# A change to a kernel

A Trainium2 kernel in Tile. Each change is traced through the code before it is run; then its result is given, and at the end why.

## The kernel

This version passes the check below. Parts that the changes do not touch are left out, as marked.

~~~python
import heapq
import itertools
from collections import defaultdict
from contextlib import ExitStack
import concourse.bass as bass
import concourse.tile as tile
from concourse import mybir
from concourse.masks import make_identity
from concourse._compat import with_exitstack
F32 = mybir.dt.float32
BF16 = mybir.dt.bfloat16
U8 = mybir.dt.uint8
I32 = mybir.dt.int32
AF = mybir.ActivationFunctionType
ALU = mybir.AluOpType
AX = mybir.AxisListType
PSUM = bass.MemoryType.PSUM
P = 128
MASKED = -(2.0**100)
START = 3.0e38
EPS = 1e-5
H2 = 8
GAT_HIGH, GAT_LOW = 2.0**45, 2.0**-45
INV_HIGH, INV_LOW = 2.0**80, 2.0**-90
def rows(w):
    return w.rearrange("(k p) f -> p k f", p=P)
def flat(a):
    return a.rearrange("f o -> (f o)")
def one_row(v):
    return v.rearrange("(o f) -> o f", o=1)
def general_path(tc, x, adj, l0_w, l0_a, l1_w, l1_a, w_qkv, ln1_g, ln1_b, ln2_g, ln2_b, w1, b1, w2, b2, l3_w, l3_a, out):
    nc = tc.nc
    B, N, C = x.shape
    NT, KC, HALF = N // P, C // P, 512
    NH, TH = N // HALF, HALF // P
    D2 = C // H2
    SCALE2 = 1.0 / float(D2) ** 0.5
    H3, _, HS3 = l3_w.shape
    with ExitStack() as ctx:
        const = ctx.enter_context(tc.tile_pool(name="g_const", bufs=1))
        state = ctx.enter_context(tc.tile_pool(name="g_state", bufs=1))
        work = ctx.enter_context(tc.tile_pool(name="g_work", bufs=2))
        small = ctx.enter_context(tc.tile_pool(name="g_small", bufs=2))
        ps_sc = ctx.enter_context(tc.tile_pool(name="g_ps_sc", bufs=2, space=PSUM))
        ps_tp = ctx.enter_context(tc.tile_pool(name="g_ps_tp", bufs=2, space=PSUM))
        ps_mm = ctx.enter_context(tc.tile_pool(name="g_ps_mm", bufs=2, space=PSUM))
        ident = const.tile([P, P], F32, name="g_ident")
        make_identity(nc, ident)
        minus_half = const.tile([P, NT], F32, name="g_minus_half")
        nc.vector.memset(minus_half, -0.5)
        def spread(v, name):
            t = const.tile([P, v.shape[0]], F32, name=name)
            nc.scalar.dma_start(out=t, in_=one_row(v).to_broadcast([P, v.shape[0]]))
            return t
        def gat_weights(w_heads, a1s, a2s, name):
            heads = len(w_heads)
            hs = C // heads
            wx = const.tile([P, KC, C + heads], F32, name=f"{name}_wx")
            wd = const.tile([P, KC, heads], F32, name=f"{name}_wd")
            for h in range(heads):
                nc.scalar.dma_start(out=wx[:, :, h * hs : (h + 1) * hs], in_=rows(w_heads[h]))
            for h in range(heads):
                for a, to in ((a1s[h], wx[:, :, C + h]), (a2s[h], wd[:, :, h])):
                    ab = work.tile([P, hs], F32, tag="ab", name="g_ab")
                    nc.scalar.dma_start(out=ab, in_=one_row(a).to_broadcast([P, hs]))
                    for k in range(KC):
                        scr = work.tile([P, hs], F32, tag="ab", name="g_scr")
                        nc.vector.scalar_tensor_tensor(
                            scr, wx[:, k, h * hs : (h + 1) * hs], 1.0, ab, ALU.mult, ALU.mult,
                            accum_out=to[:, k : k + 1],
                        )
            return wx, wd
# ... lines 73 to 78 left out
        mask_nz = const.tile([P, NT, N], BF16, name="g_mask_nz")
        mask_pos = const.tile([P, NT, N], BF16, name="g_mask_pos")
        for t in range(NT):
            at = work.tile([P, N], I32, tag="u", name="g_at")
# ... lines 83 to 85 left out
        qkv_sb = const.tile([P, KC, 3 * C], F32, name="g_qkv")
        nc.scalar.dma_start(out=qkv_sb, in_=rows(w_qkv))
        w1_sb = const.tile([P, KC, C], F32, name="g_w1")
        nc.scalar.dma_start(out=w1_sb, in_=rows(w1))
        w2_sb = const.tile([P, KC, C], F32, name="g_w2")
        nc.scalar.dma_start(out=w2_sb, in_=rows(w2))
        b1_sb = const.tile([P, KC, 1], F32, name="g_b1")
        nc.scalar.dma_start(out=b1_sb, in_=b1.rearrange("(k p o) -> p k o", p=P, o=1))
        g1_sb, be1_sb = spread(ln1_g, "g_g1"), spread(ln1_b, "g_be1")
        g2_sb, be2_sb = spread(ln2_g, "g_g2"), spread(ln2_b, "g_be2")
        b2_sb = spread(b2, "g_b2")
        def norm_stats(src):
            stats = small.tile([P, NT, 2], F32, tag="stats", name="g_stats")
            for t in range(NT):
                st = small.tile([P, 6], F32, tag="bn", name="g_st")
                nc.vector.bn_stats(st, src[:, t, :])
                nc.vector.bn_aggr(stats[:, t, :], st)
            r = small.tile([P, NT], F32, tag="rstd", name="g_rstd")
            nc.gpsimd.tensor_scalar(r, stats[:, :, 1], EPS, None, ALU.add)
            nc.gpsimd.tensor_tensor(r, r, minus_half, ALU.pow)
            return stats, r
        def transpose_rows(src, dst, t, func):
            tp = ps_tp.tile([P, KC, P], F32, tag="tp", name="g_tp")
            for k in range(KC):
                nc.tensor.transpose(tp[:, k, :], src[:, k * P : (k + 1) * P], ident)
            nc.scalar.activation(dst[:, :, t * P : (t + 1) * P], tp, func)
        def project(dst, lhsT, rhs):
            for k in range(KC):
                nc.tensor.matmul(dst, lhsT=lhsT[:, k, :], rhs=rhs[:, k, :], start=(k == 0), stop=(k == KC - 1))
        def layer_of(xb, layer):
# ... lines 116 to 123 left out
            hT = state.tile([P, KC, N], F32, tag="hT", name="g_hT")
            y = state.tile([P, NT, C], F32, tag="y", name="g_y")
            for t in range(NT):
                xn = work.tile([P, C], F32, tag="xn", name="g_xn")
# ... lines 128 to 131 left out
            if layer == 2:
                qT = state.tile([P, KC, N], F32, tag="qT", name="g_qT")
                kT = state.tile([P, KC, N], F32, tag="kT", name="g_kT")
                for m in range(2 * KC):
                    for n in range(NH):
                        cols = slice(n * HALF, (n + 1) * HALF)
                        pm = ps_mm.tile([P, HALF], F32, tag="mm", name="g_pm")
                        project(pm, qkv_sb[:, :, m * P : (m + 1) * P], hT[:, :, cols])
                        nc.scalar.copy((qT, kT)[m // KC][:, m % KC, cols], pm)
            v = state.tile([P, NT, C + H3], F32, tag="v", name="g_v")
            for t in range(NT):
                pm = ps_mm.tile([P, HALF], F32, tag="mm", name="g_pm")
                project(pm[:, :width], hT[:, :, t * P : (t + 1) * P], wx)
                nc.scalar.copy(v[:, t, :width], pm[:, :width])
            for h in range(heads):
                if layer != 2:
                    dps = ps_sc.tile([P, N], F32, tag="sc", name="g_dps")
# ... lines 149 to 155 left out
                    dst = work.tile([P, N], F32, tag="dst", name="g_dst")
                    nc.scalar.copy(dst, dps)
                for t in range(NT):
                    u = work.tile([P, N], F32, tag="u", name="g_u")
                    top = small.tile([P, 1], F32, tag="top", name="g_top")
                    neg = small.tile([P, 2], F32, tag="neg", name="g_neg")
                    total = small.tile([P, 1], F32, tag="total", name="g_total")
                    if layer == 2:
                        r0, k = (h * D2) % P, (h * D2) // P
                        sc = ps_sc.tile([P, N], F32, tag="sc", name="g_sc")
# ... lines 166 to 175 left out
                    else:
# ... lines 177 to 180 left out
                        t1 = work.tile([P, N], F32, tag="t1", name="g_t1")
# ... lines 182 to 186 left out
                    pT = work.tile([P, NT, P], F32, tag="pT", name="g_pT")
                    for n in range(NH):
                        tp = ps_tp.tile([P, TH, P], F32, tag="tp", name="g_tpp")
# ... lines 190 to 193 left out
                    av = ps_mm.tile([P, HALF], F32, tag="mm", name="g_av")
                    for j in range(NT):
                        nc.tensor.matmul(av[:, :hs], lhsT=pT[:, j, :], rhs=v[:, j, cols], start=(j == 0), stop=(j == NT - 1))
                    inv = small.tile([P, 1], F32, tag="inv", name="g_inv")
# ... lines 198 to 201 left out
                    else:
                        nc.vector.tensor_scalar(yt, av[:, :hs], inv, None, ALU.mult)
            if layer == 0:
                for t in range(NT):
                    nc.vector.scalar_tensor_tensor(xb[:, t, :], y[:, t, :], 0.0, xb[:, t, :], ALU.max, ALU.add)
            elif layer == 2:
                feed_forward(xb, y)
            else:
                for t in range(NT):
                    e = work.tile([P, C], F32, tag="xn", name="g_e")
                    nc.vector.tensor_scalar(e, y[:, t, :], 0.0, None, ALU.min)
                    nc.scalar.activation(e, e, AF.Exp)
                    nc.vector.scalar_tensor_tensor(e, y[:, t, :], 0.0, e, ALU.max, ALU.add)
                    nc.vector.scalar_tensor_tensor(xb[:, t, :], e, -1.0, xb[:, t, :], ALU.add, ALU.add)
        def feed_forward(xb, y):
            stats, r = norm_stats(y)
            xT = state.tile([P, KC, N], F32, tag="qT", name="g_xT")
            uT = state.tile([P, KC, N], F32, tag="kT", name="g_uT")
            for t in range(NT):
                yt = y[:, t, :]
                nc.vector.scalar_tensor_tensor(yt, yt, stats[:, t, 0:1], g1_sb, ALU.subtract, ALU.mult)
                nc.vector.scalar_tensor_tensor(yt, yt, r[:, t : t + 1], be1_sb, ALU.mult, ALU.add)
                transpose_rows(yt, xT, t, AF.Copy)
                nc.gpsimd.tensor_add(yt, yt, b2_sb)
            for m in range(KC):
                for n in range(NH):
                    cols = slice(n * HALF, (n + 1) * HALF)
                    pm = ps_mm.tile([P, HALF], F32, tag="mm", name="g_pm")
                    project(pm, w1_sb[:, :, m * P : (m + 1) * P], xT[:, :, cols])
                    nc.scalar.activation(uT[:, m, cols], pm, AF.Relu, bias=b1_sb[:, m, :])
            for t in range(NT):
                pm = ps_mm.tile([P, HALF], F32, tag="mm", name="g_pm")
                project(pm[:, :C], uT[:, :, t * P : (t + 1) * P], w2_sb)
                nc.vector.tensor_add(y[:, t, :], y[:, t, :], pm[:, :C])
            stats, r = norm_stats(y)
            for t in range(NT):
                yt, xt = y[:, t, :], xb[:, t, :]
                nc.vector.scalar_tensor_tensor(yt, yt, stats[:, t, 0:1], g2_sb, ALU.subtract, ALU.mult)
                nc.vector.scalar_tensor_tensor(yt, yt, r[:, t : t + 1], be2_sb, ALU.mult, ALU.add)
                nc.gpsimd.tensor_add(xt, xt, yt)
        with tc.For_i(0, B, 1) as b:
            xb = state.tile([P, NT, C], F32, tag="x", name="g_x")
            nc.sync.dma_start(out=xb, in_=x[bass.ds(b, 1)].rearrange("o (t p) c -> p (o t) c", p=P))
            for layer in range(4):
                layer_of(xb, layer)
            nc.sync.dma_start(out=out[bass.ds(b, 1)].rearrange("o (t p) c -> p (o t) c", p=P), in_=xb)
def fast_path(tc, bad, x, adj, l0_w, l0_a, l1_w, l1_a, w_qkv, ln1_g, ln1_b, ln2_g, ln2_b, w1, b1, w2, b2, l3_w, l3_a, out):
    nc = tc.nc
    B, N, C = x.shape
    assert B % 2 == 0 and B > 2
    NT, KC, HALF = N // P, C // P, 512
    NH, TH = N // HALF, HALF // P
    D2 = C // H2
    SCALE2 = 1.0 / float(D2) ** 0.5
    H3, _, HS3 = l3_w.shape
    ALPHA = {0: 0.01, 1: 0.2, 3: 0.2}
    HEADS = {0: 1, 1: 1, 2: H2, 3: H3}
    QUAD = P // D2
    ctx = ExitStack()
    with ctx:
        const = ctx.enter_context(tc.tile_pool(name="const", bufs=1))
        state = ctx.enter_context(tc.tile_pool(name="state", bufs=2))
        work = ctx.enter_context(tc.tile_pool(name="work", bufs=2))
        small = ctx.enter_context(tc.tile_pool(name="small", bufs=2))
        ps_sc = ctx.enter_context(tc.tile_pool(name="ps_sc", bufs=2, space=PSUM))
        ps_acc = ctx.enter_context(tc.tile_pool(name="ps_acc", bufs=2, space=PSUM))
        ps_mm = ctx.enter_context(tc.tile_pool(name="ps_mm", bufs=2, space=PSUM))
        ctx.enter_context(tc.manual_schedule())
        xs = {}
        def load_x(b):
            xs[b] = state.tile([P, NT, C], F32, tag="x", name=f"x{b}", bufs=3)
            nc.sync.dma_start(out=xs[b], in_=x[b].rearrange("(t p) c -> p t c", p=P))
        load_x(0)
        ident = const.tile([P, P], F32, name="ident")
        make_identity(nc, ident)
        ident_b = work.tile([P, P], BF16, tag="o", name="ident_b", bufs=2)
        nc.vector.tensor_copy(ident_b, ident)
        minus_half = const.tile([P, 1], F32, name="minus_half")
        nc.vector.memset(minus_half, -0.5)
        def spread(v, name):
            t = const.tile([P, v.shape[0]], F32, name=name)
            nc.scalar.dma_start(out=t, in_=one_row(v).to_broadcast([P, v.shape[0]]))
            return t
        def gat_weights(w_heads, a1s, a2s, alpha, name):
            heads = len(w_heads)
            hs = C // heads
            wx = const.tile([P, KC, C + 3 * heads], F32, name=f"{name}_wx")
            for h in range(heads):
                nc.scalar.dma_start(out=wx[:, :, h * hs : (h + 1) * hs], in_=rows(w_heads[h]))
            for h in range(heads):
                for a, uses in ((a1s[h], ((0, alpha - 1.0),)), (a2s[h], ((1, 1.0 - alpha), (2, alpha)))):
                    ab = work.tile([P, hs], F32, tag="xn", name="ab", bufs=3)
                    nc.scalar.dma_start(out=ab, in_=one_row(a).to_broadcast([P, hs]))
                    for part, factor in uses:
                        for k in range(KC):
                            col = C + part * heads + h
                            scr = work.tile([P, hs], F32, tag="xn", name="scr", bufs=3)
                            nc.vector.scalar_tensor_tensor(
                                scr, wx[:, k, h * hs : (h + 1) * hs], factor, ab, ALU.mult, ALU.mult,
                                accum_out=wx[:, k, col : col + 1],
                            )
            return wx
        wx0 = gat_weights([l0_w], [flat(l0_a[:C])], [flat(l0_a[C:])], ALPHA[0], "l0")
        mask_nz = const.tile([P, NT, N], U8, name="mask_nz")
        mask_pos = const.tile([P, NT, N], U8, name="mask_pos")
        degree = const.tile([P, 2, NT], F32, name="degree")
        for t in range(NT):
            edges = work.tile([P, N], I32, tag="p", name="edges", bufs=9)
            nc.sync.dma_start(out=edges, in_=adj[t * P : (t + 1) * P, :])
            for which, (op, mask) in enumerate(((ALU.not_equal, mask_nz), (ALU.is_gt, mask_pos))):
                m = work.tile([P, N], BF16, tag="p", name="m", bufs=9)
                nc.vector.tensor_scalar(m, edges, 0.0, 0.0, op, ALU.add, accum_out=degree[:, which, t : t + 1])
                tp = ps_mm.tile([P, NT, P], BF16, tag="mm", name="tp_mask")
                for j in range(NT):
                    nc.tensor.transpose(tp[:, j, :], m[:, j * P : (j + 1) * P], ident_b)
                nc.scalar.copy(mask[:, :, t * P : (t + 1) * P], tp)
        load_x(1)
        load_x(2)
        wx1 = gat_weights([l1_w], [flat(l1_a[:C])], [flat(l1_a[C:])], ALPHA[1], "l1")
        qkv_sb = const.tile([P, KC, 3 * C], F32, name="qkv_sb")
        nc.scalar.dma_start(out=qkv_sb, in_=rows(w_qkv))
        w1_sb = const.tile([P, KC, C], F32, name="w1_sb")
        nc.scalar.dma_start(out=w1_sb, in_=rows(w1))
        w2_sb = const.tile([P, KC, C], F32, name="w2_sb")
        nc.scalar.dma_start(out=w2_sb, in_=rows(w2))
        b1_sb = const.tile([P, KC, 1], F32, name="b1_sb")
        nc.scalar.dma_start(out=b1_sb, in_=b1.rearrange("(k p o) -> p k o", p=P, o=1))
        g1_sb, be1_sb = spread(ln1_g, "g1_sb"), spread(ln1_b, "be1_sb")
        g2_sb, be2_sb = spread(ln2_g, "g2_sb"), spread(ln2_b, "be2_sb")
        b2_sb = spread(b2, "b2_sb")
        wx3 = gat_weights(
            [l3_w[h] for h in range(H3)], [l3_a[h, :HS3] for h in range(H3)],
            [l3_a[h, HS3:] for h in range(H3)], ALPHA[3], "l3",
        )
        WX = {0: wx0, 1: wx1, 2: qkv_sb[:, :, 2 * C :], 3: wx3}
        gat_seen = const.tile([P, 2, 3 * B], F32, name="gat_seen")
        inv_seen = const.tile([P, 2, B], F32, name="inv_seen")
        stages_t = [const.tile([P, HALF], F32, name=f"turned{i}") for i in range(2)]
# ... lines 340 to 344 left out
        number = itertools.count()
        def later(delay, fn, pe=0.0, dve=0.0):
            heapq.heappush(queue, (clock[0] + delay, next(number), fn, pe, dve))
        def step():
            due_at, _, fn, pe, dve = heapq.heappop(queue)
            clock[0] = max(clock[0], due_at) + pe
            fn()
            return pe, dve
        def side_work(most_pe, most_dve):
            pe = dve = 0.0
            while queue and queue[0][0] <= clock[0] and pe < most_pe and dve < most_dve:
                more_pe, more_dve = step()
                pe, dve = pe + more_pe, dve + more_dve
        def chain(*steps):
            def link(i):
                delay, fn, pe, dve, free = steps[i]
                def run():
                    if free is not None and not free():
                        later(0.5, run, 0.0, 0.0)
                        return
                    fn()
                    if i + 1 < len(steps):
                        link(i + 1)
                later(delay * haste[0], run, pe, dve)
            link(0)
        haste = [1.0]
        class Ring:
            def __init__(self, bufs, make):
                self.bufs, self.make, self.open = bufs, make, []
            def free(self):
                return len(self.open) < self.bufs or not self.open[-self.bufs][0]
            def take(self):
                assert self.free()
                self.open.append([True])
                return self.make(), self.open[-1]
        rings = {
            "xn": Ring(3, lambda: work.tile([P, C], F32, tag="xn", name="xn", bufs=3)),
            "hT": Ring(4, lambda: state.tile([P, KC, HALF], F32, tag="hT", name="hT", bufs=4)),
        }
        class Stage:
            def __init__(self, layer, b):
                self.layer, self.b, self.ready, self.next = layer, b, False, None
                self.done = 0
                self.heads = HEADS[layer]
                self.hs = C // self.heads
                self.began = False
            def begin(self):
                if self.began:
                    return
                self.began = True
                L = self.layer
# ... lines 396 to 401 left out
                self.v = state.tile([P, NT, self.heads, self.hs + 1], F32, tag=f"v{place}", name="v", bufs=1)
                if L == 2:
                    self.qT = state.tile([P, KC, N], F32, tag="big", name="qT", bufs=4)
                    self.kT = state.tile([P, KC, N], F32, tag="big", name="kT", bufs=4)
                    self.inv = small.tile([P, NH * 2 * 2, TH, 2], F32, tag="inv2", name="inv2")
                    nc.gpsimd.memset(self.v[:, :, :, self.hs], 1.0)
                else:
                    self.e = small.tile([P, NT, 3 * self.heads], F32, tag="e", name="e", bufs=4)
                if L in (2, 3):
                    self.y = state.tile([P, NT, C], F32, tag="y", name="y")
        def stats_of(src):
            st = small.tile([P, 6], F32, tag="bn", name="st", bufs=3)
            nc.vector.bn_stats(st, src)
            stats = small.tile([P, 2], F32, tag="stats", name="stats", bufs=10)
            nc.vector.bn_aggr(stats, st)
            r = small.tile([P, 1], F32, tag="rstd", name="rstd", bufs=10)
            nc.gpsimd.tensor_scalar(r, stats[:, 1:2], EPS, None, ALU.add)
            nc.gpsimd.tensor_tensor(r, r, minus_half, ALU.pow)
            return stats[:, 0:1], r
        def affine(y, m, r, g, b):
            nc.scalar.activation(y, y, AF.Identity, scale=-1.0, bias=m)
            nc.vector.scalar_tensor_tensor(y, y, r, g, ALU.mult, ALU.mult)
            nc.gpsimd.tensor_tensor(y, b, y, ALU.subtract)
        def transpose_rows(src, dst, t, func, scale=1.0):
            tp = ps_mm.tile([P, KC, P], F32, tag="mm", name="tp")
            for k in range(KC):
                nc.tensor.transpose(tp[:, k, :], src[:, k * P : (k + 1) * P], ident)
            nc.scalar.activation(dst[:, :, t * P : (t + 1) * P], tp, func, scale=scale)
        def project(dst, lhsT, rhs):
            for k in range(KC):
                nc.tensor.matmul(dst, lhsT=lhsT[:, k, :], rhs=rhs[:, k, :], start=(k == 0), stop=(k == KC - 1))
        def way_in(s, t, delay):
            s.begin()
            box = {}
            def stats():
                box["m"], box["r"] = stats_of(xs[s.b][:, t, :])
            def norm():
                xn, box["xn_open"] = rings["xn"].take()
                box["xn"] = xn
                if s.layer in (0, 3):
                    nc.scalar.activation(xn, xs[s.b][:, t, :], AF.Identity, scale=-1.0, bias=box["m"])
                    return
                nc.vector.tensor_scalar(xn, xs[s.b][:, t, :], box["m"], box["r"], ALU.subtract, ALU.mult)
                if s.layer == 2:
                    nc.vector.tensor_scalar(s.y[:, t, :], xn, 0.0, None, ALU.max)
            n, i = t // TH, t % TH
            def turn():
                if i == 0:
                    s.hT[n], s.hT_open[n] = rings["hT"].take()
                transpose_rows(box["xn"], s.hT[n], i, AF.Relu, -1.0 if s.layer in (0, 3) else 1.0)
                box["xn_open"][0] = False
            def values():
                w = WX[s.layer]
                width = w.shape[2]
                pm = ps_mm.tile([P, HALF], F32, tag="mm", name="pm")
                project(pm[:, :width], s.hT[n][:, :, i * P : (i + 1) * P], w)
                heads = pm[:, :C].rearrange("p (h d) -> p h d", h=s.heads)
                if s.layer == 2:
                    nc.scalar.copy(s.v[:, t, :, : s.hs], heads)
                    return
                scale = s.e[:, t, 2 * s.heads :]
                if s.layer in (0, 3):
                    nc.scalar.activation(s.e[:, t, :], pm[:, C:width], AF.Exp, scale=box["r"])
                    both = small.tile([P, s.heads], F32, tag="both", name="both", bufs=3)
                    nc.vector.tensor_scalar(both, scale, box["r"], None, ALU.mult)
                    scale = both
                else:
                    nc.scalar.activation(s.e[:, t, :], pm[:, C:width], AF.Exp)
                if s.heads == 1:
                    nc.scalar.activation(s.v[:, t, 0, :C], pm[:, :C], AF.Identity, scale=scale)
                else:
                    nc.vector.tensor_tensor(
                        s.v[:, t, :, : s.hs], heads, scale.unsqueeze(2).to_broadcast([P, s.heads, s.hs]), ALU.mult
                    )
            def last():
                values()
                s.done += 1
                if s.layer == 2 and i == TH - 1:
                    for m in range(2 * KC):
                        later(0.5 * m, lambda m=m: queries_keys(s, m, n), 1.7)
                elif i == TH - 1:
                    s.hT_open[n][0] = False
                    if s.done == NT:
                        later(1.0, lambda: see_gat(s))
            chain(
                (delay, stats, 0.0, 0.6, None),
                (3.0, norm, 0.0, (0.0, 0.4, 0.7, 0.0)[s.layer], rings["xn"].free),
                (4.0, turn, 0.2, 0.0, rings["hT"].free if i == 0 else lambda: n in s.hT),
                (3.0, last, 0.9, 0.4 if s.layer == 3 else 0.0, lambda: s.done == t),
            )
        def queries_keys(s, m, n):
            cols = slice(n * HALF, (n + 1) * HALF)
            pm = ps_mm.tile([P, HALF], F32, tag="mm", name="pm")
            project(pm, qkv_sb[:, :, m * P : (m + 1) * P], s.hT[n])
            dst = (s.qT, s.kT)[m // KC][:, m % KC, cols]
            nc.scalar.copy(dst, pm)
            if m == 2 * KC - 1:
                s.hT_open[n][0] = False
                s.ready = n == NH - 1
        def see_gat(s):
            H = s.heads
            s.ready = True
            i = {0: 0, 1: B, 3: 2 * B}[s.layer] + s.b
            if H == 1:
                nc.gpsimd.tensor_copy(s.v[:, :, :, s.hs], s.e[:, :, 2 * H :])
            nc.vector.tensor_reduce(gat_seen[:, 0, i : i + 1], s.e, AX.XY, ALU.add)
            nc.vector.tensor_reduce(gat_seen[:, 1, i : i + 1], s.e[:, :, H : 2 * H], AX.XY, ALU.min)
        def gat_front(s, n, h, box):
            H = s.heads
            mask = mask_nz if s.layer == 0 else mask_pos
            cols = slice(n * HALF, (n + 1) * HALF)
            def spread_source():
                rp = ps_sc.tile([P, HALF], F32, tag="sc", name="rp")
                for i in range(TH):
                    nc.tensor.matmul(
                        rp[:, i * P : (i + 1) * P], lhsT=s.e[:, n * TH + i, h : h + 1].to_broadcast([P, P]),
                        rhs=ident, start=True, stop=True,
                    )
                box["r"] = work.tile([P, HALF], F32, tag="r", name="r", bufs=2)
                nc.scalar.copy(box["r"], rp)
            def weights(j):
                if j % 2 == 0:
                    box[j // 2] = work.tile([P, 2, HALF], F32, tag="p", name="p", bufs=9)
                nc.vector.scalar_tensor_tensor(
                    box[j // 2][:, j % 2, :], box["r"], s.e[:, j, H + h : H + h + 1], mask[:, j, cols], ALU.max, ALU.mult
                )
            return [spread_source] + [lambda j=j: weights(j) for j in range(NT)]
        def gat_back(s, n, h, box):
            def group(i, part, parts):
                if part == 0:
                    box["av"] = ps_acc.tile([P, HALF], F32, tag="acc", name="av")
                av = box["av"]
                each = NT // parts
                for j in range(part * each, (part + 1) * each):
                    nc.tensor.matmul(
                        av[:, : s.hs + 1], lhsT=box[j // 2][:, j % 2, i * P : (i + 1) * P], rhs=s.v[:, j, h, :],
                        start=(j == 0), stop=(j == NT - 1),
                    )
                if part == parts - 1:
                    gat_out(s, n * TH + i, h, av)
            parts = 2 if s.heads == 1 else 1
            return [lambda i=i, q=q: group(i, q, parts) for i in range(TH) for q in range(parts)]
        def gat_out(s, t, h, av):
            hs = s.hs
            inv = small.tile([P, 1], F32, tag="inv", name="inv", bufs=4)
            nc.vector.reciprocal(inv, av[:, hs : hs + 1])
            xt = xs[s.b][:, t, :]
            if s.layer == 0:
                o = work.tile([P, C], F32, tag="o", name="o", bufs=2)
# ... lines 551 to 553 left out
            elif s.layer == 1:
                ex = work.tile([P, C], F32, tag="o", name="ex", bufs=2)
                o = work.tile([P, C], F32, tag="o", name="o", bufs=2)
                nc.scalar.activation(ex, av[:, :C], AF.Exp, scale=inv)
                nc.scalar.activation(o, av[:, :C], AF.Relu, scale=inv)
                def add():
                    nc.vector.scalar_tensor_tensor(xt, ex, 1.0, xt, ALU.min, ALU.add)
                    nc.vector.scalar_tensor_tensor(xt, o, -1.0, xt, ALU.add, ALU.add)
                later(1.5, add, 0.0, 0.9)
                way_in(s.next, t, 3.0)
        def pair_sources(s, hp, hh):
            h = 2 * hp + hh
            rp = ps_sc.tile([P, N], F32, tag="sc", name="rp2")
            for i in range(NT):
                nc.tensor.matmul(
                    rp[:, i * P : (i + 1) * P], lhsT=s.e[:, i, h : h + 1].to_broadcast([P, P]), rhs=ident,
                    start=True, stop=True,
                )
            if hh == 0:
                s.r[hp] = state.tile([P, 2, N], F32, tag="big", name="r2", bufs=4)
            nc.scalar.copy(s.r[hp][:, hh, :], rp)
        def pair_front(s, hp, j, box):
            H = s.heads
            def weights():
                for hh in range(2):
                    col = H + 2 * hp + hh
                    p = s.p[hp, j, hh] = work.tile([P, N], F32, tag="p", name="p2", bufs=9)
                    nc.vector.scalar_tensor_tensor(
                        p, s.r[hp][:, hh, :], s.e[:, j, col : col + 1], mask_pos[:, j, :], ALU.max, ALU.mult
                    )
            return [weights]
        def pair_back(s, hp, j, box):
            H, hs = s.heads, s.hs
            W = P // (2 * NH)
            def both(matmul):
                for jj in (j // 2 * 2, j // 2 * 2 + 1):
                    for n in range(NH):
                        for hh in range(2):
                            matmul(jj, n, hh, 2 * hp + hh, s.p[hp, jj, hh][:, n * HALF : (n + 1) * HALF])
            def values():
                if j == 0:
                    s.acc = [ps_acc.tile([P, HALF], F32, tag="acc", name="acc2") for _ in range(NH)]
                both(lambda jj, n, hh, h, p: nc.tensor.matmul(
                    s.acc[n][hh * hs : (hh + 1) * hs, :], lhsT=s.v[:, jj, h, :hs], rhs=p,
                    start=(jj == 0), stop=(jj == NT - 1),
                ))
                if j == NT - 2:
                    for n in range(NH):
                        nc.scalar.copy(quarters(s)[:, n, :], s.acc[n])
            def totals():
                if j == 1:
                    s.sums = ps_sc.tile([P, 2, HALF], F32, tag="sc", name="sums")
                both(lambda jj, n, hh, h, p: nc.tensor.matmul(
                    s.sums[(2 * n + hh) * W : (2 * n + hh + 1) * W, 0, :],
                    lhsT=s.e[:, jj, 2 * H + h : 2 * H + h + 1].to_broadcast([P, W]), rhs=p,
                    start=(jj == 0), stop=(jj == NT - 1),
                ))
                if j == NT - 1:
                    pair_out(s, hp)
            return [totals if j % 2 else values]
        def quarters(s):
            return s.y.rearrange("p t c -> p (t c)").rearrange("p (f q) -> p f q", f=2 * NH)
        def pair_out(s, hp):
            hs = s.hs
            W = P // (2 * NH)
            y4 = quarters(s)
            sums = work.tile([P, HALF], F32, tag="elu", name="sums_sb", bufs=1)
            nc.scalar.copy(sums, s.sums[:, 0, :])
            inv = small.tile([P, TH, NH, 2], F32, tag="inv3", name="inv3")
            def turn_sums():
                tp = ps_mm.tile([P, TH, P], F32, tag="mm", name="tps")
                for i in range(TH):
                    nc.tensor.transpose(tp[:, i, :], sums[:, i * P : (i + 1) * P], ident)
                ends = tp.rearrange("p t (g w) -> p t g w", w=W)[:, :, :, 0]
                nc.vector.reciprocal(inv.rearrange("p t n h -> p t (n h)"), ends)
            later(2.0, turn_sums, 0.4, 0.2)
            for n in range(NH):
# ... lines 631 to 634 left out
                def turn(n=n, y3=y3, xo=xo):
                    tp = ps_mm.tile([P, TH, P], F32, tag="mm", name="tpv")
                    for i in range(TH):
                        nc.tensor.transpose(tp[:, i, :], y4[:, n, i * P : (i + 1) * P], ident)
                    nc.vector.tensor_tensor(
                        y3.rearrange("p t (h d) -> p t h d", h=2), tp.rearrange("p t (h d) -> p t h d", h=2),
                        inv[:, :, n, :].unsqueeze(3).to_broadcast([P, TH, 2, hs]), ALU.mult,
                    )
                    nc.gpsimd.tensor_scalar(xo, xo, -1.0, None, ALU.add)
                def power(ex=ex, y3=y3):
                    nc.scalar.activation(ex, y3, AF.Exp)
                def leave(n=n, ts=ts, ex=ex, y3=y3, xo=xo):
                    nc.vector.scalar_tensor_tensor(xo, y3, 0.0, xo, ALU.max, ALU.add)
                    nc.vector.scalar_tensor_tensor(xo, ex, 1.0, xo, ALU.min, ALU.add)
                    if hp == s.heads // 2 - 1:
                        for t0 in range(n * TH, (n + 1) * TH, TH // 2):
                            nc.sync.dma_start(
                                out=out[s.b, t0 * P : (t0 + TH // 2) * P, :].rearrange("(t p) c -> p t c", p=P),
                                in_=xs[s.b][:, t0 : t0 + TH // 2, :],
                            )
                        if n == NH - 1 and s.b + 3 < B:
                            load_x(s.b + 3)
                chain((3.0 + 1.5 * n, turn, 0.4, 0.7, None), (3.0, power, 0.0, 0.0, None), (3.0, leave, 0.0, 1.4, None))
        def dot_front(s, n, g, j, box):
            def scores():
                cols = slice(n * HALF, (n + 1) * HALF)
                scs = []
                for pair in range(QUAD // 2):
                    sc = ps_sc.tile([P, 2, HALF], F32, tag="sc", name="sc")
# ... lines 664 to 670 left out
                for pair, sc in enumerate(scs):
                    p = box[pair] = work.tile([P, 2, HALF], F32, tag="p", name="pe", bufs=9)
                    nc.scalar.activation(p, sc, AF.Exp, scale=SCALE2)
            def masked():
                m = mask_pos[:, j, n * HALF : (n + 1) * HALF].unsqueeze(1).to_broadcast([P, 2, HALF])
                for pair in range(QUAD // 2):
                    nc.vector.tensor_tensor(box[pair], box[pair], m, ALU.mult)
            return [scores, masked]
        def dot_back(s, n, g, j, box):
            def values():
                for pair in range(QUAD // 2):
                    if j == 0:
                        s.acc[pair] = ps_acc.tile([P, HALF], F32, tag="acc", name="acc")
# ... lines 684 to 693 left out
        def dot_out(s, n, g, pair, acc):
# ... lines 695 to 702 left out
            def turn():
                tp = ps_mm.tile([P, TH, P], F32, tag="mm", name="tpo")
                for i in range(TH):
                    nc.tensor.transpose(tp[:, i, :used], st[:used, i * P : (i + 1) * P], ident[:used, :used])
                halves = tp.rearrange("p t (hh d) -> p t hh d", hh=2)
                nc.vector.reciprocal(inv, halves[:, :, :, D2])
                z = work.tile([P, TH, 2, D2], F32, tag="z", name="z", bufs=2)
                nc.vector.tensor_tensor(
                    z, halves[:, :, :, :D2], inv.unsqueeze(3).to_broadcast([P, TH, 2, D2]), ALU.mult
                )
                yt = s.y[:, ts, c0 : c0 + 2 * D2]
                nc.gpsimd.tensor_add(yt, yt, z.rearrange("p t hh d -> p t (hh d)"))
            def see():
                nc.vector.tensor_reduce(inv_seen[:, 0, s.b : s.b + 1], s.inv, AX.XYZ, ALU.add)
                nc.vector.tensor_reduce(inv_seen[:, 1, s.b : s.b + 1], s.inv, AX.XYZ, ALU.min)
            def last():
                turn()
                s.turned += 1
                if s.turned % (KC * QUAD // 2) == 0:
                    feed_forward(s, n)
                    if n == NH - 1:
                        later(1.0, see, 0.0, 0.5)
            later(3.0, last, 0.4, 0.7)
        def feed_forward(s, n):
# ... lines 727 to 731 left out
                def stats(yt=yt, box=box):
                    box["m"], box["r"] = stats_of(yt)
                def norm(yt=yt, box=box):
                    affine(yt, box["m"], box["r"], g1_sb, be1_sb)
                def turn(yt=yt, i=i):
                    if i == 0:
                        T_of["x"], T_of["x_open"] = rings["hT"].take()
                    transpose_rows(yt, T_of["x"], i, AF.Copy)
                    nc.gpsimd.tensor_add(yt, yt, b2_sb)
                def turned(turn=turn):
                    turn()
                    T_of["turned"] += 1
                    if T_of["turned"] == TH:
                        chain((2.5, lambda: first(0), 1.7, 0.0, rings["hT"].free), (0.5, lambda: first(1), 1.7, 0.0, None))
# ... lines 746 to 749 left out
            def first(m):
                pm = ps_mm.tile([P, HALF], F32, tag="mm", name="pm")
                project(pm, w1_sb[:, :, m * P : (m + 1) * P], T_of["x"])
                if m == 0:
                    T_of["u"], T_of["u_open"] = rings["hT"].take()
                nc.scalar.activation(T_of["u"][:, m, :], pm, AF.Relu, bias=b1_sb[:, m, :])
                if m == KC - 1:
                    T_of["x_open"][0] = False
                    for i in range(TH):
                        finish(n * TH + i, i)
            def finish(t, i):
                box = {}
                def second():
                    yt = s.y[:, t, :]
                    pm = ps_mm.tile([P, HALF], F32, tag="mm", name="pm")
                    project(pm[:, :C], T_of["u"][:, :, i * P : (i + 1) * P], w2_sb)
                    nc.vector.tensor_add(yt, yt, pm[:, :C])
                    box["m"], box["r"] = stats_of(yt)
                    T_of["used"] = T_of.get("used", 0) + 1
                    if T_of["used"] == TH:
                        T_of["u_open"][0] = False
                def norm():
                    yt, xt = s.y[:, t, :], xs[s.b][:, t, :]
                    affine(yt, box["m"], box["r"], g2_sb, be2_sb)
                    nc.gpsimd.tensor_add(xt, xt, yt)
                    way_in(s.next, t, 3.0)
# ... lines 776 to 780 left out
        def keys_of(s):
            if s.layer == 2:
                return [(n, g, j) for n in range(NH) for g in range(KC) for j in range(NT)]
            if s.layer == 3:
                return [(hp, j) for hp in range(s.heads // 2) for j in range(NT)]
            return [(n, h) for n in range(NH) for h in range(s.heads)]
        order = [(0, 0), (0, 1), (1, 0), (1, 1)]
        for b in range(0, B, 2):
            order += [(2, b), (2, b + 1), (3, b), (0, b + 2), (3, b + 1), (0, b + 3), (1, b + 2), (1, b + 3)]
        sequence = [(by_key[key], k) for key in order if key in by_key for k in keys_of(by_key[key])]
        PARTS = {2: (dot_front, dot_back), 3: (pair_front, pair_back)}
        items = []
        for s, key in sequence:
            box = {}
            front, back = PARTS.get(s.layer, (gat_front, gat_back))
            items.append((s, key, front(s, *key, box), back(s, *key, box)))
        slots = [(i, fn) for i, (_, _, _, back) in enumerate(items) for fn in back]
        first_slot = {}
        for at_slot, (i, _) in enumerate(slots):
            first_slot.setdefault(i, at_slot)
        due, after = defaultdict(list), defaultdict(list)
        early = []
        for i, (s, key, front, _) in enumerate(items):
            first = first_slot[i]
            if s.layer == 2:
                due[first - 2].append((s, front[0]))
                after[first - 2].append((s, front[1]))
            elif s.layer == 3:
                hp, j = key
                if j == 0:
                    for hh in range(2):
                        due[first - 5 + 2 * hh].append((s, lambda s=s, hp=hp, hh=hh: pair_sources(s, hp, hh)))
                after[first - 3].append((s, front[0]))
            else:
                before = items[i - 1][0] if i else s
                lead = 0 if before.next is s else 3 if before.layer == 3 else 8
                for f, piece in enumerate(front):
                    slot = first - lead + f * lead // len(front)
                    (early if slot < 0 else due[slot]).append((s, piece))
        def settle(s):
            while not s.ready:
                assert queue
                step()
        for t in range(NT):
            way_in(by_key[0, 0], t, 1.0 * t)
        settle(by_key[0, 0])
        for s, piece in early:
            piece()
        opens = {}
        for (s, _, _, _), (after_it, _, _, _) in zip(items, items[1:]):
            if s is not after_it and after_it.layer == 0:
                opens[s] = after_it
        for at_slot, (i, fn) in enumerate(slots):
            s = items[i][0]
            if s in opens:
# ... lines 836 to 838 left out
            haste[0] = 0.6 if s.layer < 2 else 1.0
            for fs, piece in due[at_slot]:
                settle(fs)
                piece()
            fn()
            for fs, piece in after[at_slot]:
                settle(fs)
                piece()
            clock[0] += {2: 3.0, 3: 2.8}.get(s.layer, 1.75)
            if s.layer == 2:
# ... lines 849 to 855 left out
        checks = ((gat_seen[:, 0, :], GAT_HIGH, ALU.is_le), (gat_seen[:, 1, :], GAT_LOW, ALU.is_ge),
                  (inv_seen[:, 0, :], INV_HIGH, ALU.is_le), (inv_seen[:, 1, :], INV_LOW, ALU.is_ge),
                  (degree.rearrange("p w t -> p (w t)"), 1.0, ALU.is_ge))
        ok = const.tile([P, len(checks)], F32, name="ok")
        for i, (seen, bound, op) in enumerate(checks):
            held = small.tile([P, 3 * B], F32, tag="held", name="held")[:, : seen.shape[1]]
            nc.vector.tensor_scalar(held, seen, bound, None, op)
            nc.vector.tensor_reduce(ok[:, i : i + 1], held, AX.X, ALU.min)
        broken = const.tile([P, 2], F32, name="broken")
        nc.vector.tensor_reduce(broken[:, 0:1], ok, AX.X, ALU.min)
        nc.vector.tensor_scalar(broken[:, 0:1], broken[:, 0:1], -1.0, 1.0, ALU.mult, ALU.add)
        nc.vector.memset(broken[:, 1:2], 1.0)
        count = ps_mm.tile([P, HALF], F32, tag="mm", name="count")
        nc.tensor.matmul(count[:1, :1], lhsT=broken[:, 0:1], rhs=broken[:, 1:2], start=True, stop=True)
        nc.vector.tensor_copy(bad, count[:1, :1])
@with_exitstack
def kernel_body(ctx: ExitStack, tc: tile.TileContext, *args):
    nc = tc.nc
    flag = ctx.enter_context(tc.tile_pool(name="flag", bufs=1))
    bad = flag.tile([1, 1], I32, name="bad")
    fast_path(tc, bad, *args)
    found = nc.values_load(bad[0:1, 0:1], min_val=0, max_val=P)
    with tc.If(found > 0):
        general_path(tc, *args)
_INS = [
    "x", "adj", "L0_gnn_W", "L0_gnn_a", "L1_gnn_W", "L1_gnn_a", "L2_gnn_w_qkv", "L2_gnn_ln1_g",
    "L2_gnn_ln1_b", "L2_gnn_ln2_g", "L2_gnn_ln2_b", "L2_gnn_w1", "L2_gnn_b1", "L2_gnn_w2",
    "L2_gnn_b2", "L3_gnn_W", "L3_gnn_a",
]
def kernel(**inputs):
# ... lines 886 to 892 left out
    for name in _INS:
        a = _np.ascontiguousarray(inputs[name])
        arrays[f"in_{name}_dram"] = a
        args.append(nc.dram_tensor(f"in_{name}_dram", a.shape, _mybir.dt.from_np(a.dtype), kind="ExternalInput").ap())
    shape = inputs["x"].shape
    args.append(nc.dram_tensor("out_0_dram", shape, _mybir.dt.from_np(_np.dtype("float32")), kind="ExternalOutput").ap())
    with _tile.TileContext(nc) as tc:
# ... lines 900 to 903 left out
~~~

## The check

Each version is built for the chip and then run in the instruction-level simulator with its race detector on. The run must end, and the outputs must be finite and agree with the reference within bounds. A version can fail by a data race, a semaphore race, a deadlock, NaN or inf, wrong values, a read of memory that it has not written, or a refusal by the build. The simulator fills memory that was never written with NaN and refuses most reads of bytes that still belong to an earlier tile. Tile gives a tile its slot at its first write; tiles of one tag take their slots in the order in which the code first writes them, while other ready work may be reordered; a deadlock over slots is found when the kernel is built.

## Change 1, to the kernel above

~~~diff
--- before.py
+++ after.py
@@ -270,70 +270,77 @@
         xs = {}
         def load_x(b):
             xs[b] = state.tile([P, NT, C], F32, tag="x", name=f"x{b}", bufs=3)
-            nc.sync.dma_start(out=xs[b], in_=x[b].rearrange("(t p) c -> p t c", p=P))
+            for n in range(NH):
+                ts = slice(n * TH, (n + 1) * TH)
+                nc.sync.dma_start(out=xs[b][:, ts, :], in_=x[b, n * HALF : (n + 1) * HALF, :].rearrange("(t p) c -> p t c", p=P))
         load_x(0)
         ident = const.tile([P, P], F32, name="ident")
         make_identity(nc, ident)
-        ident_b = work.tile([P, P], BF16, tag="o", name="ident_b", bufs=2)
+        ident_b = const.tile([P, P], BF16, name="ident_b")
         nc.vector.tensor_copy(ident_b, ident)
         minus_half = const.tile([P, 1], F32, name="minus_half")
         nc.vector.memset(minus_half, -0.5)
         def spread(v, name):
             t = const.tile([P, v.shape[0]], F32, name=name)
-            nc.scalar.dma_start(out=t, in_=one_row(v).to_broadcast([P, v.shape[0]]))
+            nc.sync.dma_start(out=t, in_=one_row(v).to_broadcast([P, v.shape[0]]))
             return t
-        def gat_weights(w_heads, a1s, a2s, alpha, name):
+        def gat_weights(eng, w_heads, a, alpha, name):
             heads = len(w_heads)
             hs = C // heads
             wx = const.tile([P, KC, C + 3 * heads], F32, name=f"{name}_wx")
             for h in range(heads):
-                nc.scalar.dma_start(out=wx[:, :, h * hs : (h + 1) * hs], in_=rows(w_heads[h]))
-            for h in range(heads):
-                for a, uses in ((a1s[h], ((0, alpha - 1.0),)), (a2s[h], ((1, 1.0 - alpha), (2, alpha)))):
-                    ab = work.tile([P, hs], F32, tag="xn", name="ab", bufs=3)
-                    nc.scalar.dma_start(out=ab, in_=one_row(a).to_broadcast([P, hs]))
+                eng.dma_start(out=wx[:, :, h * hs : (h + 1) * hs], in_=rows(w_heads[h]))
+            ab = work.tile([P, 2 * C], F32, tag="p", name="ab", bufs=9)
+            eng.dma_start(out=ab, in_=one_row(a).to_broadcast([P, 2 * C]))
+            def fill(h):
+                for half, uses in ((0, ((0, alpha - 1.0),)), (1, ((1, 1.0 - alpha), (2, alpha)))):
                     for part, factor in uses:
                         for k in range(KC):
                             col = C + part * heads + h
-                            scr = work.tile([P, hs], F32, tag="xn", name="scr", bufs=3)
+                            scr = work.tile([P, HALF], F32, tag="elu", name="scr", bufs=1)
                             nc.vector.scalar_tensor_tensor(
-                                scr, wx[:, k, h * hs : (h + 1) * hs], factor, ab, ALU.mult, ALU.mult,
+                                scr[:, :hs], wx[:, k, h * hs : (h + 1) * hs], factor,
+                                ab[:, (2 * h + half) * hs : (2 * h + half + 1) * hs], ALU.mult, ALU.mult,
                                 accum_out=wx[:, k, col : col + 1],
                             )
-            return wx
-        wx0 = gat_weights([l0_w], [flat(l0_a[:C])], [flat(l0_a[C:])], ALPHA[0], "l0")
+            return wx, [lambda h=h: fill(h) for h in range(heads)]
+        wx0, fill0 = gat_weights(nc.scalar, [l0_w], flat(l0_a), ALPHA[0], "l0")
+        edges = [state.tile([P, 2, N], I32, tag="big", name="edges", bufs=4) for _ in range(NT // 2)]
+        for t in range(NT):
+            nc.sync.dma_start(out=edges[t // 2][:, t % 2, :], in_=adj[t * P : (t + 1) * P, :])
+        load_x(1)
+        wx1, fill1 = gat_weights(nc.sync, [l1_w], flat(l1_a), ALPHA[1], "l1")
+        wx3, fill3 = gat_weights(
+            nc.sync, [l3_w[h] for h in range(H3)], l3_a.rearrange("h a -> (h a)"), ALPHA[3], "l3"
+        )
+        qkv_sb = const.tile([P, KC, 3 * C], F32, name="qkv_sb")
+        nc.sync.dma_start(out=qkv_sb, in_=rows(w_qkv))
+        load_x(2)
+        w1_sb = const.tile([P, KC, C], F32, name="w1_sb")
+        nc.sync.dma_start(out=w1_sb, in_=rows(w1))
+        w2_sb = const.tile([P, KC, C], F32, name="w2_sb")
+        nc.sync.dma_start(out=w2_sb, in_=rows(w2))
+        b1_sb = const.tile([P, KC, 1], F32, name="b1_sb")
+        nc.sync.dma_start(out=b1_sb, in_=b1.rearrange("(k p o) -> p k o", p=P, o=1))
+        g1_sb, be1_sb = spread(ln1_g, "g1_sb"), spread(ln1_b, "be1_sb")
+        g2_sb, be2_sb = spread(ln2_g, "g2_sb"), spread(ln2_b, "be2_sb")
+        b2_sb = spread(b2, "b2_sb")
+        WX = {0: wx0, 1: wx1, 2: qkv_sb[:, :, 2 * C :], 3: wx3}
         mask_nz = const.tile([P, NT, N], U8, name="mask_nz")
         mask_pos = const.tile([P, NT, N], U8, name="mask_pos")
         degree = const.tile([P, 2, NT], F32, name="degree")
-        for t in range(NT):
-            edges = work.tile([P, N], I32, tag="p", name="edges", bufs=9)
-            nc.sync.dma_start(out=edges, in_=adj[t * P : (t + 1) * P, :])
-            for which, (op, mask) in enumerate(((ALU.not_equal, mask_nz), (ALU.is_gt, mask_pos))):
-                m = work.tile([P, N], BF16, tag="p", name="m", bufs=9)
-                nc.vector.tensor_scalar(m, edges, 0.0, 0.0, op, ALU.add, accum_out=degree[:, which, t : t + 1])
-                tp = ps_mm.tile([P, NT, P], BF16, tag="mm", name="tp_mask")
-                for j in range(NT):
-                    nc.tensor.transpose(tp[:, j, :], m[:, j * P : (j + 1) * P], ident_b)
-                nc.scalar.copy(mask[:, :, t * P : (t + 1) * P], tp)
-        load_x(1)
-        load_x(2)
-        wx1 = gat_weights([l1_w], [flat(l1_a[:C])], [flat(l1_a[C:])], ALPHA[1], "l1")
-        qkv_sb = const.tile([P, KC, 3 * C], F32, name="qkv_sb")
-        nc.scalar.dma_start(out=qkv_sb, in_=rows(w_qkv))
-        w1_sb = const.tile([P, KC, C], F32, name="w1_sb")
-        nc.scalar.dma_start(out=w1_sb, in_=rows(w1))
-        w2_sb = const.tile([P, KC, C], F32, name="w2_sb")
-        nc.scalar.dma_start(out=w2_sb, in_=rows(w2))
-        b1_sb = const.tile([P, KC, 1], F32, name="b1_sb")
-        nc.scalar.dma_start(out=b1_sb, in_=b1.rearrange("(k p o) -> p k o", p=P, o=1))
-        g1_sb, be1_sb = spread(ln1_g, "g1_sb"), spread(ln1_b, "be1_sb")
-        g2_sb, be2_sb = spread(ln2_g, "g2_sb"), spread(ln2_b, "be2_sb")
-        b2_sb = spread(b2, "b2_sb")
-        wx3 = gat_weights(
-            [l3_w[h] for h in range(H3)], [l3_a[h, :HS3] for h in range(H3)],
-            [l3_a[h, HS3:] for h in range(H3)], ALPHA[3], "l3",
-        )
-        WX = {0: wx0, 1: wx1, 2: qkv_sb[:, :, 2 * C :], 3: wx3}
+        MASKS = ((ALU.not_equal, mask_nz), (ALU.is_gt, mask_pos))
+        flags = state.tile([P, NT * C], F32, tag="y", name="flags").bitcast(BF16)
+        def mask_of(which, t):
+            op, mask = MASKS[which]
+            m = flags[:, (t % 4) * N : (t % 4 + 1) * N]
+            nc.vector.tensor_scalar(
+                m, edges[t // 2][:, t % 2, :], 0.0, 0.0, op, ALU.add, accum_out=degree[:, which, t : t + 1]
+            )
+            tp = ps_mm.tile([P, NT, P], BF16, tag="mm", name="tp_mask")
+            for j in range(NT):
+                nc.tensor.transpose(tp[:, j, :], m[:, j * P : (j + 1) * P], ident_b)
+            nc.scalar.copy(mask[:, :, t * P : (t + 1) * P], tp)
         gat_seen = const.tile([P, 2, 3 * B], F32, name="gat_seen")
         inv_seen = const.tile([P, 2, B], F32, name="inv_seen")
         stages_t = [const.tile([P, HALF], F32, name=f"turned{i}") for i in range(2)]
@@ -823,9 +830,17 @@
                 step()
         for t in range(NT):
             way_in(by_key[0, 0], t, 1.0 * t)
+        for piece in fill0:
+            piece()
         settle(by_key[0, 0])
+        for t in range(TH):
+            mask_of(0, t)
         for s, piece in early:
             piece()
+        for i, piece in enumerate(fill1 + [lambda t=t: mask_of(0, t) for t in range(TH, NT)] + fill3):
+            later(0.5 + 1.5 * i, piece, 0.6, 1.3)
+        for t in range(NT):
+            later(20.0 + 3.0 * t, lambda t=t: mask_of(1, t), 0.6, 1.3)
         opens = {}
         for (s, _, _, _), (after_it, _, _, _) in zip(items, items[1:]):
             if s is not after_it and after_it.layer == 0:
~~~

### Trace

1. Hunks in order.
 - `load_x`: one DMA per half n into `xs[b][:, ts, :]` (state, tag x, bufs=3).
 - `ident_b`: moves from work tag o to const, +256 B per partition.
 - `spread` and the other weight loads, l0's apart: nc.scalar becomes nc.sync.
 - `gat_weights`: one `ab` [P, 2C] in work tag p; `scr` in tag elu (bufs=1); the DVE products become closures `fill(h)`.
 - `edges`: NT//2 tiles [P, 2, N] I32 in state tag big (bufs=4).
 - Mask building becomes `mask_of(which, t)`, with `flags` in state tag y, bitcast to BF16, and `tp_mask` in ps_mm.
 - Schedule: `fill0` before `settle`; `mask_of(0, t)` for t < TH before `early`; everything else goes through `later`.

2. Sizes. The shapes are not printed, so they are inferred. `tp_mask` [P, NT, P] BF16 fills exactly one 2 KiB bank at NT=8. `edges` makes NT//2 tiles against bufs=4. `flags` uses `t % 4`, and NT*C F32 words give 4*N BF16 elements at C=256. This fits N=1024, NT=8, NH=2, TH=4, C=256, KC=2. PSUM is then 2*2 + 2 + 2 = 8 banks, unchanged.

3. `load_x`: n=0 writes t 0..3 from rows 0..511, n=1 writes t 4..7 from rows 512..1023. Together they cover the whole tile, and the DRAM and SBUF shapes both read [128, 4, 256]. Closed by the slice `ts`.

4. Does `ab` index the right vectors? For l0 and l1, hs=C and h=0: half 0 reads 0:C, half 1 reads C:2C, as with the old `l0_a[:C]` and `l0_a[C:]`. For l3, row h of `l3_a` is 2*hs long, so (2h+half)*hs is the half of that row. Last head h=3, half=1, hs=64: 448:512, inside 2C=512. Closed.

5. `scr` is [P, 512] F32 in tag elu, the same 2048 B as `sums_sb`. It is written on VectorE and never read, and each `scr` is dead before the next. `accum_out` fills columns of wx. For wx0, `values` runs inside `settle`, after `for piece in fill0: piece()`; the `way_in` calls before it only queue work. Closed.

6. `flags`: slice (t%4)*N:(t%4+1)*N, last end 4096 of 4096 BF16 elements. t=4 reuses t=0's bytes after the transposes of t=0, an order that Tile's tracking supplies. The transposes are bf16 in and out with unit step and even runs of 128, which the Trainium skill, "PSUM — Partial Sum Buffer", says land each element at its own address. The output write to U8 goes to SBUF by ScalarE. Legal.

7. Tags big and y: stage (2, 0) begins from `way_in(s.next, ...)` in gat_out of (1, 0), slots 32 and up, about 56 clock units in. The last `mask_of(1, 7)` is due at 20+21=41. The edges and flags should be finished by then, subject to backlog; the side work lines 849 to 855 are left out.

8. Tag p, 9 slots: ab0, ab1 and ab3 take the first three, then item 0 takes four, item 1 four. Item 1's fourth tile reuses ab1's slot. The first p tile of the next item comes near slot 8, clock +14, and may reuse ab3's slot. The last fill3 piece is at i=8, due +12.5. A backlog could put this VectorE write before the fill that releases ab3's slot, which would be a deadlock only if no other slot of the tag could come free. The side_work limits are unseen, so the backlog is possible, and the deadlock is not shown.

9. Who writes mask_nz before its first read? `mask_of(0, t)` writes `mask[:, :, t*P:(t+1)*P]`, so t=0..3 fill query columns 0:512 for every j, and t=4..7 fill 512:1024. Before `early`, only t=0..3 run.

10. Item 0 is stage (0, 0), n=0. Its lead is 8 (`before = s`, and `before.next` is not s), so slots -8 + f*8//9 run from -8 to -1: all early. They read cols 0:512, which are written. Closed.

11. Item 1 is stage (0, 0), n=1. Item 0 has TH*2=8 back pieces, so first=8. `before` is the same stage and its `next` is the layer 1 stage, so the lead is 8. Slot = 8 - 8 + f*8//9 with 9 pieces: f=0 (`spread_source`) at 0, f=1 (`weights(0)`) at 8//9=0, f=2 at 1, f=5 at 4, f=8 at 7. So `weights(0)` sits in due[0].

12. It reads `mask[:, j, cols]` with cols=512:1024, j=0, from mask_nz. Is that written by slot 0? `fill1` has one closure, so `mask_of(0, 4..7)` are i=1..4, due at clock +2.0, +3.5, +5.0 and +6.5. They run only when `step` pops them. At slot 0, `settle(fs)` finds `ready` already True and pops nothing, `early` pops nothing, and no slot has yet added 1.75 to the clock.

13. Could the omitted lines 836 to 838 run them? They stand under `if s in opens`, and their content is not printed. Visible `side_work` requires `queue[0][0] <= clock[0]`, and the earliest mask piece is 2.0 ahead. After slot 0 the clock is +1.75 plus step costs, so slots 1 to 3 would also race the four pieces. Nothing visible makes the four pieces precede `weights(0)`.

14. Does Tile's tracking rescue the order? It derives dependencies from trace order. The read is traced before the ScalarE copy that writes those columns, so the later write merely waits for the read. The read takes bytes of a const tile that were never written. In the old code all eight t were copied before any stage piece.

15. mask_pos for layer 1: (1, 0) n=0 starts at slot 24 (+42) and needs t 0..3, due by +29; n=1 starts at slot 32 (+56) and needs t=7, due +41. There is slack here, unlike for mask_nz.

16. Weighing: the tag p deadlock near slot 8 is not shown and depends on unseen limits. The mask_nz read in due[0] follows from the printed slot arithmetic. The forecast is a read of unwritten SBUF by `weights(0)` of stage (0, 0), n=1. If the simulator let the u8 bytes through, wrong values would result instead.

Verdict before the run: it reads memory that it has not written, or goes out of bounds (chance of passing: 10 in 100).

### Result

The version read memory that it had not written, or went out of bounds.

~~~text
RuntimeError: Attempt to read data for sbuf tensor mask_nz_145 (id: 32) accessed memory that's uninitialized
~~~

## Trying a fix

Steps 11 to 14 found it: the uninitialized tensor `mask_nz_145` is the const tile `mask_nz`, read by `weights(0)` of stage (0, 0), n=1, in `due[0]`, while its columns 512:1024 wait in `later`. The queued `mask_of(1, t)` pieces depend on backlog before slots 24 and 32.

~~~diff
--- before.py
+++ after.py
@@ -838,8 +838,10 @@
         for s, piece in early:
             piece()
-        for i, piece in enumerate(fill1 + [lambda t=t: mask_of(0, t) for t in range(TH, NT)] + fill3):
+        for t in range(TH, NT):
+            mask_of(0, t)
+        for i, piece in enumerate(fill1 + fill3):
             later(0.5 + 1.5 * i, piece, 0.6, 1.3)
         for t in range(NT):
-            later(20.0 + 3.0 * t, lambda t=t: mask_of(1, t), 0.6, 1.3)
+            due[TH * 2 + 2 * t].append((by_key[0, 0], lambda t=t: mask_of(1, t)))
         opens = {}
         for (s, _, _, _), (after_it, _, _, _) in zip(items, items[1:]):
~~~

Columns 512:1024 of `mask_nz` are now traced after `early` and before slot 0. The `mask_pos` pieces stand at slots 8, 10, up to 22, all before the layer 1 read at slot 24, whatever the backlog. No tile or byte is added, and four fewer pieces queue ahead of `fill3`, which eases the tag p worry. Left are the unseen side work limits, on which the release of `ab` and a late `fill3` rest. Chance of passing: 86 in 100.

The patched version passed the check.

The run confirms that the patched version reads no unwritten bytes in the simulator; it was not run on a chip. The patch cures the fault. The message names `mask_nz` and not the instruction that reads it; that the first such read is `weights(0)` of stage (0, 0), n=1, follows from the printed slots and due times. The patch gives up queueing `mask_of(0, 4..7)` and the eight `mask_pos` pieces, which now sit at fixed places. That second move was not tested alone, so its need is not proven. `fill1` and `fill3` still reach their readers only by due times in `later`.

## Why change 1 failed

The deciding rule comes from the language: Tile orders accesses as the code traces them, so a copy traced later only waits for the read. Before the change, the whole `for t in range(NT):` mask loop ran before any stage, which put every copy ahead of every reader.

By the code a chip would be harmed too, since the weights would be multiplied by leftover bytes instead of the adjacency mask (not run).

The trace in hindsight. The forecast before the change's run was right, by the right cause. Steps 11 and 12 decided it, and their slots and due times hold when recounted. Step 13 leaned on left-out lines under `if s in opens`; stage (0, 0) is in `opens`, so they do run at slot 0, and the result shows they did not write the mask in time. Step 2's shapes are inferred. Step 8's tag p doubt also stands in the patched version, with `fill3` last due at 6.5 instead of 12.5; that version passed, so no deadlock arose there. None arose in the failing version either: its error comes from the run, and a deadlock over slots is found when the kernel is built.

To carry over. When set-up writes are moved into a software queue with due times, compute the trace position of the first reader of each column range, including readers hoisted ahead by a lead, and check that every write to that range on which the reader depends is traced before it.
